# A change to a kernel

A Trainium2 kernel in raw Bass. Each change is traced through the code before it is run; then its result is given, and at the end why.

## The inputs

From the reference program:

~~~python
kernel_name = 'mk_recurrent_d1_jaxref_r4_7b965c'
~~~

The reference program's inputs, by name, type and shape:

~~~text
L0_attn_x: float32 [4, 1024, 256]
L0_attn_time_mix_k: float32 [256]
L0_attn_time_mix_v: float32 [256]
L0_attn_time_mix_r: float32 [256]
L0_attn_time_decay: float32 [256]
L0_attn_time_first: float32 [256]
L0_attn_Wk: float32 [256, 256]
L0_attn_Wv: float32 [256, 256]
L0_attn_Wr: float32 [256, 256]
L0_attn_Wo: float32 [256, 256]
L0_attn_ln_w: float32 [256]
L0_attn_ln_b: float32 [256]
L0_ffn_router_weight: float32 [8, 256]
L0_ffn_correction_bias: float32 [8]
L0_ffn_w_gate: float32 [8, 256, 128]
L0_ffn_w_up: float32 [8, 256, 128]
L0_ffn_w_down: float32 [8, 128, 256]
L0_ffn_sw_gate: float32 [256, 128]
L0_ffn_sw_up: float32 [256, 128]
L0_ffn_sw_down: float32 [128, 256]
~~~

## The kernel

This version passes the check below. Parts that the changes do not touch are left out, as marked.

~~~python
from contextlib import ExitStack
import concourse.bass as bass
from concourse import mybir
F32 = mybir.dt.float32
F32R = mybir.dt.float32r
BF16 = mybir.dt.bfloat16
I32 = mybir.dt.int32
U32 = mybir.dt.uint32
ALU = mybir.AluOpType
ACT = mybir.ActivationFunctionType
AX = mybir.AxisListType
ds = bass.ds
P = 128
BATCH, SEQ, C = 4, 1024, 256
TOKENS = BATCH * SEQ
KC = C // P
EXPERTS, INNER, TOPK = 8, 128, 2
TILES = TOKENS // P
GROUP = 512
GT = GROUP // P
GROUPS = TOKENS // GROUP
ROW = C + 2
SORTED_TILES = TOKENS * TOPK // P + EXPERTS
SORTED_ROWS = SORTED_TILES * P
EW = 2 * KC * INNER + C
SHARED = EXPERTS
# ... lines 27 to 29 left out
XRING, YRING = 8, 8
def half_tiles(s):
    return (s - 5) // 2 + 1
def run_steps(eng, step, load_weights=None):
# ... lines 34 to 39 left out
            step(k * XRING + XRING + u, u + XRING, k * (XRING // 2) + half_tiles(u + XRING))
# ... lines 41 to 47 stand in the diff
    out_tiles = out.rearrange("b (j p) c -> p (b j) c", p=P)
    expert_tiles = expert_rows.rearrange("(j p k) c -> p j (k c)", p=P, k=TOPK)
    with ExitStack() as ctx:
        def sb(name, shape, dt=F32):
            return ctx.enter_context(nc.sbuf_tensor(name, shape, dt))
        def sem(name):
            return ctx.enter_context(nc.semaphore(name))
        rows = sb("rows", [P, TILES, ROW])
# ... lines 56 to 63 stand in the diff
        in_lo = sb("in_lo", [P, 2, KC * GROUP], F32R)
        mid_hi = sb("mid_hi", [P, 2, GROUP], F32R)
        mid_lo = sb("mid_lo", [P, 2, GROUP], F32R)
        xring = sb("xring", [P, XRING, ROW])
        pad_row = sb("pad_row", [P, ROW])
        dest = sb("dest", [P, XRING], U32)
        vec = sb("vec", [P, 7, KC])
        mk, mv, mr, v_decay, v_first, ln_w, ln_b = range(7)
        bias_sb = sb("bias_sb", [P, EXPERTS])
        router_f = sb("router_f", [P, KC, EXPERTS])
        decay = sb("decay", [P, KC])
        first = sb("first", [P, KC])
        stats = sb("stats", [P, TILES, 6])
        mean = sb("mean", [P, TILES])
        var = sb("var", [P, TILES])
        rstd = sb("rstd", [P, TILES])
# ... lines 80 to 83 left out
        before = sb("before", [P, P], BF16)
# ... lines 85 to 92 left out
        int_tmp = sb("int_tmp", [P, SORTED_TILES], I32)
# ... lines 94 to 101 stand in the diff
        GK = KC * GROUP
        z = scratch[:, 0:GK].rearrange("p (t c) -> p t c", t=GT)
# ... lines 104 to 120 stand in the diff
        x_norm = xring[:, :, 0:C]
        bank = ctx.enter_context(nc.psum_tensor("bank", [P, 8, GROUP], F32))
# ... lines 123 to 137 stand in the diff
        rstd2_set = sem("rstd2_set")
        xn_set, t_done, thi_set, tlo_set = sem("xn_set"), sem("t_done"), sem("thi_set"), sem("tlo_set")
        gate_done, up_done, silu_set, h_set = sem("gate_done"), sem("up_done"), sem("silu_set"), sem("h_set")
# ... lines 141 to 152 stand in the diff
        e_y_set = [sem("e_y_even_set"), sem("e_y_odd_set")]
        dest_set, scatter_ready = sem("dest_set"), sem("scatter_ready")
        part_set, routed_set, sum_set, silu_y_set = sem("part_set"), sem("routed_set"), sem("sum_set"), sem("silu_y_set")
        gated_set, out_set = sem("gated_set"), sem("out_set")
        block = ctx.enter_context(nc.Block())
        def f32(ap):
            return ap.bitcast(F32)
        @block.sync
        def _(sp):
# ... lines 162 to 171 stand in the diff
                    sp.wait_ge(dest_set, i - XRING + 1)
                sp.dma_start(xring[:, slot, :], sorted_rows[ds(i * P, P), :]).then_inc(xring_in[slot], 16)
# ... lines 174 to 201 left out
        def _(pool):
# ... lines 203 to 210 left out
            nc.gpsimd.affine_select(out=before[:], in_=ones[:], compare_op=ALU.is_gt, fill=0.0, base=0,
                                    pattern=[[1, P]], channel_multiplier=-1).then_inc(const_set, 1)
            nc.gpsimd.iota(my_place[:], pattern=[[P, SORTED_TILES]], base=0, channel_multiplier=1,
                           allow_small_or_imprecise_dtypes=True).then_inc(const_set, 1)
# ... lines 215 to 242 stand in the diff
                pool.sem_inc(scatter_ready, 1)
# ... lines 244 to 252 left out
        def _(act):
# ... lines 254 to 299 stand in the diff
                shared_group(2 * k + 2, 0, False, False)
# ... lines 301 to 307 stand in the diff
            nc.scalar.activation(first[:], vec[:, v_first, :], ACT.Exp).then_inc(params_set, 1)
            def set_z(g):
                for t in range(GT):
                    nc.scalar.mul(z[:, t, :], rows[:, g * GT + t, 0:C], rstd2[:, ds(g * GT + t, 1)]).then_inc(z_set, 1)
            def set_xt(g, b):
                act.wait_ge(zt_done, g + 1)
# ... lines 314 to 361 stand in the diff
                if has(0):
# ... lines 363 to 372 left out
                if has(2):
# ... lines 374 to 376 left out
                    nc.scalar.copy(mid_hi[:, u % 2, 0:INNER], bank[:, 4 + u % 2, 0:INNER]).then_inc(e_hhi_set, 1)
                if has(3) and (u - 3) % 2 == 0:
                    act.wait_ge(e_down_done, s - 2)
# ... lines 380 to 387 stand in the diff
                for t in range(GT):
                    nc.scalar.mul(y_pair[:, b, t, 0:C], y_pair[:, b, t, 0:C],
                                  weight1[:, ds(g * GT + t, 1)]).then_inc(part_set, 1)
# ... lines 391 to 485 left out
        def _(dve):
            steps = [0]
            def link(ins):
                steps[0] += 1
                ins.then_inc(dve_step, 1)
                dve.wait_ge(dve_step, steps[0])
# ... lines 492 to 507 left out
            def inverse_root(to, n):
# ... lines 509 to 513 left out
                link(nc.vector.tensor_tensor(to[:], to[:], tmp_b[:], ALU.mult))
            nc.vector.tensor_scalar(tmp_a[:], var[:], LN_EPS, None, ALU.add).then_inc(var_eps, 1)
            inverse_root(rstd, 1)
# ... lines 517 to 559 stand in the diff
            t_lo(0, 0)
            shared_group(0, 0, True, False)
            with dve.Fori(0, (GROUPS - 4) // 2) as k:
                shared_group(2 * k + 1, 1, False, False)
                shared_group(2 * k + 2, 0, False, False)
# ... lines 565 to 641 stand in the diff
                if has(0):
                    dve.wait_ge(e_hi_set, s + 1)
                    nc.vector.tensor_tensor(in_lo[:, u % 2, 0:C], bank[:, u % 2, 0:C], f32(in_hi[:, u % 2, 0:C]),
# ... lines 645 to 667 left out
            def gate_group(g, b):
# ... lines 669 to 675 left out
                nc.vector.tensor_tensor(flat, flat, shared_out[:, ds(g * GT * C, GT * C)], ALU.add).then_inc(sum_set, 1)
                dve.wait_ge(silu_y_set, g + 1)
                nc.vector.tensor_tensor(acc, acc, rows[:, ds(g * GT, GT), 0:C], ALU.mult).then_inc(gated_set, 1)
                dve.wait_ge(gated_set, g + 1)
                nc.vector.tensor_tensor(x_again[:, b], x_again[:, b], acc, ALU.add).then_inc(out_set, 1)
                dve.wait_ge(out_set, g + 1)
            with dve.Fori(0, GROUPS // 2) as k:
                for b in range(2):
                    gate_group(2 * k + b, b)
        @block.tensor
        def _(pe):
            pe.wait_ge(const_set, 6)
            def product(out_ap, hi_l, lo_l, hi_r, lo_r, first_, last_, lolo=False):
                nc.tensor.matmul(out_ap, hi_l, hi_r, start=first_, stop=False)
                nc.tensor.matmul(out_ap, hi_l, lo_r, start=False, stop=False)
                if lolo:
                    nc.tensor.matmul(out_ap, lo_l, lo_r, start=False, stop=False)
                return nc.tensor.matmul(out_ap, lo_l, hi_r, start=False, stop=last_)
            def transposes(g, b):
                pe.wait_ge(xn_set, GT * (g + 1))
                for k in range(KC):
                    for t in range(GT):
                        mm = nc.tensor.transpose(bank[:, k, t * P:(t + 1) * P],
                                                 x_norm[:, b * GT + t, k * P:(k + 1) * P], ident[:])
                mm.then_inc(t_done, 1)
            def gate_up(g, b):
                pe.wait_ge(thi_set, g + 1)
                pe.wait_ge(tlo_set, g + 1)
                for n, done in ((0, gate_done), (1, up_done)):
                    for k in range(KC):
                        cols = slice((2 * k + n) * INNER, (2 * k + n + 1) * INNER)
                        tok = slice(k * GROUP, (k + 1) * GROUP)
                        mm = product(bank[:, 2 + n, :], wx_hi[:, SHARED, cols], wx_lo[:, SHARED, cols],
                                     in_hi[:, b, tok], in_lo[:, b, tok], k == 0, k == KC - 1)
                    mm.then_inc(done, 1)
# ... lines 711 to 720 left out
            def logits(g, b, first_):
                if not first_:
                    pe.wait_ge(logit_read, g)
                for t in range(GT):
                    for k in range(KC):
                        tok = slice(k * GROUP + t * P, k * GROUP + (t + 1) * P)
                        mm = product(bank[:, 4, t * EXPERTS:(t + 1) * EXPERTS], in_hi[:, b, tok], in_lo[:, b, tok],
                                     wr_hi[:, k, :], wr_lo[:, k, :], k == 0, k == KC - 1, lolo=True)
                mm.then_inc(logit_done, 1)
            def shared_group(g, b, first_, last_):
                if not last_:
                    pe.wait_ge(thi_set, g + 1)
# ... lines 733 to 747 stand in the diff
                shared_group(2 * k + 2, 0, False, False)
# ... lines 749 to 754 left out
            def z_transposes(g):
                pe.wait_ge(z_set, GT * (g + 1))
                for k in range(KC):
# ... lines 758 to 823 stand in the diff
            weights_of = {}
# ... lines 825 to 829 left out
            def step(s, u, half, peeled=False):
                def has(d):
                    return not peeled or 0 <= s - d < SORTED_TILES
                if has(0):
                    slot = u % XRING
# ... lines 835 to 868 left out
def kernel(**inputs):
# ... lines 870 to 872 left out
    given = {name.removeprefix("L0_"): np.asarray(a) for name, a in inputs.items()}
    def chunks(a):
        return a.reshape(KC, P, -1).transpose(1, 0, 2)
# ... lines 876 to 890 stand in the diff
    args = [nc.dram_tensor(name, a.shape, F32, kind="ExternalInput").ap() for name, a in arrays.items()]
# ... lines 892 to 895 left out
~~~

## The check

Each version is built for the chip and then run in the instruction-level simulator with its race detector on. The run must end, and the outputs must be finite and agree with the reference within bounds. A version can fail by a data race, a semaphore race, a deadlock, NaN or inf, wrong values, a read of memory that it has not written, or a refusal by the build. The simulator fills memory that was never written with NaN and refuses most reads of bytes that still belong to an earlier tile.

## Change 1, to the kernel above

~~~diff
--- before.py
+++ after.py
@@ -41,7 +41,7 @@
     load_weights and load_weights(SORTED_TILES - 3, SORTED_TILES - 3, 3)
     for s in range(SORTED_TILES, SORTED_TILES + 3):
         step(s, s, half_tiles(s), True)
-def gated_time_mix_kernel(nc, x, vectors, bias, router, attn_w, w_gate, w_up, w_down, out):
+def gated_time_mix_kernel(nc, x, vectors, bias, router, wk_wo, wr_wv, expert_w, out):
     sorted_rows = nc.dram_tensor("sorted_rows", [SORTED_ROWS, ROW], F32).ap()
     expert_rows = nc.dram_tensor("expert_rows", [TOKENS * TOPK, C], F32).ap()
     x_tiles = x.rearrange("b (j p) c -> p (b j) c", p=P)
@@ -56,8 +56,9 @@
         shared_out = sb("shared_out", [P, TILES * C])
         wx_hi = sb("wx_hi", [P, EXPERTS + 1, EW], F32R)
         wx_lo = sb("wx_lo", [P, EXPERTS + 1, EW], F32R)
-        wa_hi = sb("wa_hi", [P, 4, KC, C], F32R)
-        wa_lo = sb("wa_lo", [P, 4, KC, C], F32R)
+        wa_hi = sb("wa_hi", [P, 2, KC, C], F32R)
+        wa_lo = sb("wa_lo", [P, 2, KC, C], F32R)
+        wa = sb("wa", [P, 2, KC, C])
         wr_hi = sb("wr_hi", [P, KC, EXPERTS], F32R)
         wr_lo = sb("wr_lo", [P, KC, EXPERTS], F32R)
         in_hi = sb("in_hi", [P, 2, KC * GROUP], F32R)
@@ -94,8 +95,8 @@
         last_s = sb("last_s", [P, KC])
         scratch = sb("scratch", [P, 8196])
         shared_end = TILES * C
-        attn_stage = shared_out[:, shared_end - 4 * KC * C:shared_end].rearrange(
-            "p (w k c) -> p w k c", w=4, k=KC)
+        attn_stage = shared_out[:, shared_end - 2 * KC * C:shared_end].rearrange(
+            "p (w k c) -> p w k c", w=2, k=KC)
         stage = scratch[:, 0:9 * EW].rearrange("p (e w) -> p e w", e=9)
         silu_g = scratch[:, 9 * EW:9 * EW + GROUP]
         h_shared = scratch[:, 9 * EW + GROUP:9 * EW + 2 * GROUP]
@@ -104,17 +105,19 @@
         xt = [scratch[:, GK + h * KC * (GROUP + 1):GK + (h + 1) * KC * (GROUP + 1)].rearrange(
             "p (k t) -> p k t", k=KC) for h in range(2)]
         at = GK + 2 * KC * (GROUP + 1)
-        diff = scratch[:, at:at + GK]
-        mixed = scratch[:, at + GK:at + 2 * GK]
-        s_state = scratch[:, at + 2 * GK:at + 3 * GK]
-        rwkv = scratch[:, at + 3 * GK:at + 4 * GK]
+        diff = [scratch[:, at:at + GK], sb("diff_odd", [P, GK])[:]]
+        mix_k = scratch[:, at + GK:at + 2 * GK]
+        rwkv = scratch[:, at + 2 * GK:at + 3 * GK]
+        y_new = scratch[:, at + 3 * GK:at + 4 * GK]
         r_gate = scratch[:, at + 4 * GK:at + 5 * GK]
+        xring_flat = xring[:].rearrange("p r c -> p (r c)")
+        mix_r, mix_v = xring_flat[:, 0:GK], xring_flat[:, GK:2 * GK]
         ET = EXPERTS * TILES
-        route_tmp = [scratch[:, at + n * ET:at + (n + 1) * ET] for n in range(16)]
+        route_tmp = [scratch[:, at + GK + n * ET:at + GK + (n + 1) * ET] for n in range(15)]
         logit = scratch[:, 9 * EW + 2 * GROUP:9 * EW + 2 * GROUP + ET]
         silu_t = scratch[:, 7172:7172 + 2 * INNER].rearrange("p (b i) -> p b i", b=2)
         h_t = scratch[:, 7172 + 2 * INNER:7172 + 4 * INNER].rearrange("p (b i) -> p b i", b=2)
-        yring = scratch[:, 5 * GK:5 * GK + YRING * C].rearrange("p (r c) -> p r c", r=YRING)
+        yring = scratch[:, 0:YRING * C].rearrange("p (r c) -> p r c", r=YRING)
         y_pair = scratch[:, 0:4 * GK].rearrange("p (b t c) -> p b t c", b=2, t=GT)
         x_again = scratch[:, 4 * GK:6 * GK].rearrange("p (b t c) -> p b t c", b=2, t=GT)
         acc = scratch[:, 6 * GK:7 * GK].rearrange("p (t c) -> p t c", t=GT)
@@ -123,15 +126,16 @@
         x_in = [sem(f"x_in{c}") for c in range(4)]
         rows_kept = sem("rows_kept")
         vec_in, router_in, shared_in = sem("vec_in"), sem("router_in"), sem("shared_in")
-        attn_in, experts_in = sem("attn_in"), sem("experts_in")
+        attn_in, experts_in, wa_in = sem("attn_in"), sem("experts_in"), sem("wa_in")
         pads_out = sem("pads_out")
         scattered = [sem(f"scattered{g}") for g in range(GROUPS)]
         xring_in = [sem(f"xring_in{r}") for r in range(XRING)]
         yring_out = [sem(f"yring_out{r}") for r in range(YRING)]
         y_in = [sem(f"y_in{b}") for b in range(2)]
         out_out = [sem(f"out_out{b}") for b in range(2)]
-        pad_set, const_set = sem("pad_set"), sem("const_set")
-        attn_hi_set, experts_hi_set, expert_lo_set = sem("attn_hi_set"), sem("experts_hi_set"), sem("expert_lo_set")
+        pad_set, const_set, edge_zero = sem("pad_set"), sem("const_set"), sem("edge_zero")
+        attn_hi_set, attn_lo_set = sem("attn_hi_set"), sem("attn_lo_set")
+        experts_hi_set, experts_lo_set = sem("experts_hi_set"), sem("experts_lo_set")
         shared_w_set, params_set = sem("shared_w_set"), sem("params_set")
         dve_step = sem("dve_step")
         var_eps, root_set, norm_set = sem("var_eps"), sem("root_set"), sem("norm_set")
@@ -141,12 +145,15 @@
         hhi_set, hlo_set, down_done, down_free = sem("hhi_set"), sem("hlo_set"), sem("down_done"), sem("down_free")
         logit_done, logit_read = sem("logit_done"), sem("logit_read")
         score_set, chosen_set, counted, places_set = sem("score_set"), sem("chosen_set"), sem("counted"), sem("places_set")
-        rows_scattered = sem("rows_scattered")
-        z_set, zt_done, xt_set, mixed_set = sem("z_set"), sem("zt_done"), sem("xt_set"), sem("mixed_set")
-        mixhi_set, mixlo_set, k_done, v_done = sem("mixhi_set"), sem("mixlo_set"), sem("k_done"), sem("v_done")
-        r_done, r_set, edge_set, diff_set = sem("r_done"), sem("r_set"), sem("edge_set"), sem("diff_set")
+        z_set, zt_done, xt_set = sem("z_set"), sem("zt_done"), sem("xt_set")
+        edge_set, diff_set = sem("edge_set"), sem("diff_set")
+        mix_k_set, mix_r_set, mix_v_set = sem("mix_k_set"), sem("mix_r_set"), sem("mix_v_set")
+        k_hi_set, k_lo_set, k_done = sem("k_hi_set"), sem("k_lo_set"), sem("k_done")
+        r_done, r_set, v_done = sem("r_done"), sem("r_set"), sem("v_done")
         scan_set, k_read, v_read, rwkv_set = sem("scan_set"), sem("k_read"), sem("v_read"), sem("rwkv_set")
-        rwhi_set, rwlo_set, y_done, s_set = sem("rwhi_set"), sem("rwlo_set"), sem("y_done"), sem("s_set")
+        rwhi_set, rwlo_set, y_done = sem("rwhi_set"), sem("rwlo_set"), sem("y_done")
+        last_set = sem("last_set")
+        y_copied, s_set = sem("y_copied"), sem("s_set")
         e_t_done, e_hi_set, e_lo_set, e_gu_done = sem("e_t_done"), sem("e_hi_set"), sem("e_lo_set"), sem("e_gu_done")
         e_silu_set, e_h_set, e_ht_done = sem("e_silu_set"), sem("e_h_set"), sem("e_ht_done")
         e_hhi_set, e_hlo_set, e_down_done = sem("e_hhi_set"), sem("e_hlo_set"), sem("e_down_done")
@@ -162,10 +169,20 @@
             for c in range(4):
                 n = TILES // 4
                 sp.dma_start(rows[:, c * n:(c + 1) * n, 0:C], x_tiles[:, c * n:(c + 1) * n, :]).then_inc(x_in[c], 16)
+                if c == 0:
+                    sp.dma_start(stage[:, SHARED], expert_w[:, SHARED]).then_inc(shared_in, 16)
+            sp.dma_start(attn_stage, wk_wo).then_inc(attn_in, 16)
+            for e in range(0, EXPERTS, 4):
+                sp.dma_start(stage[:, e:e + 4], expert_w[:, e:e + 4]).then_inc(experts_in, 16)
+            sp.dma_start(wa[:], wr_wv).then_inc(wa_in, 16)
             sp.wait_ge(pad_set, 3)
+            sp.wait_ge(wa_in, 16)
             sp.dma_start(sorted_rows.rearrange("(i p) c -> p i c", p=P),
                          pad_row[:].unsqueeze(1).to_broadcast([P, SORTED_TILES, ROW])).then_inc(pads_out, 16)
-            sp.wait_ge(rows_scattered, GROUPS)
+            for g in range(GROUPS):
+                sp.wait_ge(scattered[g], 16 * TOPK * GT)
+            sp.wait_ge(r_done, 2 * GROUPS)
+            sp.wait_ge(v_done, 2 * GROUPS)
             def load_sorted(i, slot, reused):
                 if reused:
                     sp.wait_ge(e_t_done, i - XRING + 1)
@@ -215,28 +232,44 @@
             nc.gpsimd.iota(tile_no[:], pattern=[[1, SORTED_TILES]], base=0, channel_multiplier=0,
                            allow_small_or_imprecise_dtypes=True).then_inc(const_set, 1)
             pool.wait_ge(attn_hi_set, 1)
-            nc.gpsimd.tensor_tensor(wa_lo[:], attn_stage, f32(wa_hi[:]), ALU.subtract).then_inc(expert_lo_set, 1)
-            with pool.Fori(0, GROUPS // 2) as k:
-                for b in range(2):
-                    pool.wait_ge(xn_set, 2 * k * GT + (b + 1) * GT)
-                    nc.gpsimd.tensor_copy(rows[:, ds(2 * k * GT + b * GT, GT), 0:C],
-                                          x_norm[:, b * GT:(b + 1) * GT, :]).then_inc(rows_kept, 1)
-                    pool.wait_ge(experts_hi_set, 2)
-                    nc.gpsimd.tensor_tensor(wx_lo[:, ds(2 * k + b, 1)], stage[:, ds(2 * k + b, 1)],
-                                            f32(wx_hi[:, ds(2 * k + b, 1)]), ALU.subtract).then_inc(expert_lo_set, 1)
+            nc.gpsimd.tensor_tensor(wa_lo[:], attn_stage, f32(wa_hi[:]), ALU.subtract).then_inc(attn_lo_set, 1)
+            with pool.Fori(0, EXPERTS) as e:
+                pool.wait_ge(experts_hi_set, e + 1)
+                nc.gpsimd.tensor_tensor(wx_lo[:, ds(e, 1)], stage[:, ds(e, 1)],
+                                        f32(wx_hi[:, ds(e, 1)]), ALU.subtract).then_inc(experts_lo_set, 1)
+            def difference(g):
+                b = g % 2
+                pool.wait_ge(xt_set, 2 * g + 2)
+                if g >= 2:
+                    pool.wait_ge(mix_v_set, 2 * g - 2)
+                if b == 1:
+                    nc.gpsimd.tensor_copy(xt[1][:, :, 0:1], xt[0][:, :, GROUP:GROUP + 1]).then_inc(edge_set, 1)
+                    pool.wait_ge(edge_set, g // 2 + 1)
+                nc.gpsimd.tensor_tensor(diff[b].rearrange("p (k t) -> p k t", k=KC), xt[b][:, :, 1:GROUP + 1],
+                                        xt[b][:, :, 0:GROUP], ALU.subtract).then_inc(diff_set, 1)
+            def add_y(g):
+                pool.wait_ge(scattered[g], 16 * TOPK * GT)
+                pool.wait_ge(y_copied, 2 * g + 2)
+                row = rows[:, g * GT:(g + 1) * GT, 0:C]
+                nc.gpsimd.tensor_tensor(row, y_new.rearrange("p (t c) -> p t c", t=GT), row,
+                                        ALU.add).then_inc(s_set, 1)
+            pool.wait_ge(edge_zero, 1)
+            difference(0)
+            difference(1)
             pool.wait_ge(pads_out, 16)
             pool.wait_ge(places_set, 3)
+            pool.wait_ge(rows_kept, GROUPS)
             for g in range(GROUPS):
                 for t in range(g * GT, (g + 1) * GT):
                     for place in (place1, place2):
                         nc.gpsimd.indirect_dma_start(
                             sorted_rows, bass.IndirectOffsetOnAxis(ap=place[:, t:t + 1], axis=0),
                             rows[:, t, :], None).then_inc(scattered[g], 16)
+                if 1 <= g < GROUPS - 1:
+                    difference(g + 1)
                 if g >= 1:
-                    pool.wait_ge(scattered[g - 1], 16 * TOPK * GT)
-                    pool.sem_inc(rows_scattered, 1)
-            pool.wait_ge(scattered[GROUPS - 1], 16 * TOPK * GT)
-            pool.sem_inc(rows_scattered, 1)
+                    add_y(g - 1)
+            add_y(GROUPS - 1)
             def scatter(i, r, first_half):
                 pool.wait_ge(e_y_set[r % 2], first_half)
                 pool.wait_ge(dest_set, i + 1)
@@ -254,46 +287,39 @@
             act.dma_start(vec[:], vectors).then_inc(vec_in, 16)
             act.dma_start(bias_sb[:], bias).then_inc(vec_in, 16)
             act.dma_start(router_f[:], router).then_inc(router_in, 16)
-            gu_stage = stage[:, :, 0:2 * KC * INNER].rearrange("p e (k u i) -> p e k u i", k=KC, u=2)
-            for w, sem_, e in ((8, shared_in, 9), (0, experts_in, 8)):
-                for k in range(KC):
-                    act.dma_start(gu_stage[:, w:e, k, 0], w_gate[:, w:e, k, :]).then_inc(sem_, 16)
-                    act.dma_start(gu_stage[:, w:e, k, 1], w_up[:, w:e, k, :]).then_inc(sem_, 16)
-                act.dma_start(stage[:, w:e, 2 * KC * INNER:EW], w_down[:, w:e, :]).then_inc(sem_, 16)
-                if w == 8:
-                    act.dma_start(attn_stage, attn_w).then_inc(attn_in, 16)
             act.sem_inc(down_free, 1)
             for n in range(2):
                 act.wait_ge(var_eps, n + 1)
                 nc.scalar.activation(tmp_b[:], tmp_a[:], ACT.Sqrt).then_inc(root_set, 1)
-            act.wait_ge(attn_in, 16)
-            nc.scalar.copy(wa_hi[:], attn_stage).then_inc(attn_hi_set, 1)
-            act.wait_ge(experts_in, 16 * (2 * KC + 1))
-            for part in range(2):
-                e = slice(4 * part, 4 * part + 4)
-                nc.scalar.copy(wx_hi[:, e], stage[:, e]).then_inc(experts_hi_set, 1)
             def t_hi(g, b):
                 act.wait_ge(t_done, g + 1)
                 nc.scalar.copy(in_hi[:, b, :], bank[:, 0:2, :]).then_inc(thi_set, 1)
             def shared_group(g, b, first_, last_):
-                act.wait_ge(gate_done, g + 1)
-                if not first_:
-                    act.wait_ge(h_set, g)
-                nc.scalar.activation(silu_g, bank[:, 2, :], ACT.Silu).then_inc(silu_set, 1)
                 if not last_:
                     if not first_:
                         act.wait_ge(logit_done, g)
                         act.wait_ge(up_done, g)
                     t_hi(g + 1, 1 - b)
+                act.wait_ge(xn_set, g * GT + GT)
+                nc.scalar.copy(rows[:, ds(g * GT, GT), 0:C], x_norm[:, b * GT:(b + 1) * GT, :]).then_inc(rows_kept, 1)
+                act.wait_ge(gate_done, g + 1)
+                if not first_:
+                    act.wait_ge(h_set, g)
+                nc.scalar.activation(silu_g, bank[:, 2, :], ACT.Silu).then_inc(silu_set, 1)
+                if first_:
+                    act.wait_ge(experts_in, 32)
+                nc.scalar.copy(wx_hi[:, ds(g, 1)], stage[:, ds(g, 1)]).then_inc(experts_hi_set, 1)
                 act.wait_ge(h_set, g + 1)
                 nc.scalar.copy(mid_hi[:, b, :], h_shared).then_inc(hhi_set, 1)
                 if not first_:
                     shared_store(g - 1)
             def shared_store(g):
                 act.wait_ge(down_done, g + 1)
-                act.wait_ge(expert_lo_set, 1)
+                act.wait_ge(attn_lo_set, 1)
                 nc.scalar.copy(shared_out[:, ds(g * GT * C, GT * C)], bank[:, 5:7, :]).then_inc(down_free, 1)
             t_hi(0, 0)
+            act.wait_ge(attn_in, 16)
+            nc.scalar.copy(wa_hi[:], attn_stage).then_inc(attn_hi_set, 1)
             shared_group(0, 0, True, False)
             with act.Fori(0, (GROUPS - 2) // 2) as k:
                 shared_group(2 * k + 1, 1, False, False)
@@ -301,7 +327,7 @@
             shared_group(GROUPS - 1, 1, False, True)
             shared_store(GROUPS - 1)
             act.wait_ge(logit_read, GROUPS)
-            act.wait_ge(expert_lo_set, 1 + EXPERTS)
+            act.wait_ge(experts_lo_set, EXPERTS)
             nc.scalar.activation(route_tmp[1], logit, ACT.Sigmoid).then_inc(score_set, 1)
             act.wait_ge(vec_in, 32)
             nc.scalar.activation(decay[:], vec[:, v_decay, :], ACT.Sigmoid).then_inc(params_set, 1)
@@ -314,48 +340,59 @@
                 for k in range(KC):
                     nc.scalar.activation(xt[b][:, k, 1:GROUP + 1], bank[:, k, :], ACT.Identity,
                                          bias=vec[:, ln_b, k:k + 1], scale=vec[:, ln_w, k:k + 1]).then_inc(xt_set, 1)
-            def mix_hi(q, slot):
-                act.wait_ge(mixed_set, 2 * q + 2)
-                nc.scalar.copy(in_hi[:, slot, :], mixed).then_inc(mixhi_set, 1)
+            def k_hi(g):
+                act.wait_ge(mix_k_set, 2 * g + 2)
+                nc.scalar.copy(in_hi[:, 0, :], mix_k).then_inc(k_hi_set, 1)
             def rwkv_hi(g):
-                act.wait_ge(rwkv_set, g + 1)
-                nc.scalar.copy(mid_hi[:], rwkv).then_inc(rwhi_set, 1)
-            def mix_group(g, b, first_, last_):
-                if not first_:
-                    act.wait_ge(r_done, 2 * g)
-                mix_hi(3 * g, (3 * b) % 2)
-                if not last_:
-                    if not first_:
-                        act.wait_ge(mixed_set, 6 * g)
+                for k in range(KC):
+                    act.wait_ge(rwkv_set, 2 * g + k + 1)
+                    nc.scalar.copy(mid_hi[:, k, :], rwkv[:, k * GROUP:(k + 1) * GROUP]).then_inc(rwhi_set, 1)
+            def gate_r(g, k):
+                act.wait_ge(r_done, 2 * g + k + 1)
+                nc.scalar.activation(r_gate[:, k * GROUP:(k + 1) * GROUP], bank[:, 6, :],
+                                     ACT.Sigmoid).then_inc(r_set, 1)
+            def copy_y(g, pair, first_):
+                act.wait_ge(y_done, 2 * g + pair + 1)
+                if pair == 0 and not first_:
+                    act.wait_ge(s_set, g)
+                nc.scalar.copy(y_new[:, pair * GROUP:(pair + 1) * GROUP],
+                               bank[:, 7 if pair == 0 else 0, :]).then_inc(y_copied, 1)
+            def mix_group(g, b, before_=True, before2=True, after1=True, after2=True):
+                if after1:
+                    if before_:
+                        act.wait_ge(mix_v_set, 2 * g)
                     set_xt(g + 1, 1 - b)
-                    if last_ is not None:
-                        set_z(g + 2)
-                if not first_:
+                if before_:
                     rwkv_hi(g - 1)
-                    act.wait_ge(v_done, g)
-                mix_hi(3 * g + 1, (3 * b + 1) % 2)
-                for k in range(KC):
-                    act.wait_ge(r_done, 2 * g + k + 1)
-                    nc.scalar.activation(r_gate[:, k * GROUP:(k + 1) * GROUP], bank[:, 6, :],
-                                         ACT.Sigmoid).then_inc(r_set, 1)
-                act.wait_ge(k_done, g + 1)
-                mix_hi(3 * g + 2, (3 * b + 2) % 2)
+                if after2:
+                    set_z(g + 2)
+                gate_r(g, 0)
+                if before_:
+                    copy_y(g - 1, 0, not before2)
+                gate_r(g, 1)
+                if after1:
+                    act.wait_ge(k_done, g + 1)
+                    k_hi(g + 1)
+                if before_:
+                    copy_y(g - 1, 1, not before2)
             act.wait_ge(rstd2_set, 1)
-            act.wait_ge(expert_lo_set, 1 + EXPERTS)
-            act.wait_ge(hlo_set, GROUPS)
+            act.wait_ge(rows_kept, GROUPS)
             set_z(0)
             set_xt(0, 0)
+            act.wait_ge(zt_done, 1)
             set_z(1)
             act.wait_ge(logit_done, GROUPS)
-            act.wait_ge(up_done, GROUPS)
-            mix_group(0, 0, True, False)
+            k_hi(0)
+            mix_group(0, 0, before_=False, before2=False)
+            mix_group(1, 1, before2=False)
             with act.Fori(0, (GROUPS - 4) // 2) as k:
-                mix_group(2 * k + 1, 1, False, False)
-                mix_group(2 * k + 2, 0, False, False)
-            mix_group(GROUPS - 3, 1, False, False)
-            mix_group(GROUPS - 2, 0, False, None)
-            mix_group(GROUPS - 1, 1, False, True)
+                mix_group(2 * k + 2, 0)
+                mix_group(2 * k + 3, 1)
+            mix_group(GROUPS - 2, 0, after2=False)
+            mix_group(GROUPS - 1, 1, after1=False, after2=False)
             rwkv_hi(GROUPS - 1)
+            for pair in range(2):
+                copy_y(GROUPS - 1, pair, False)
             def step(s, u, half, peeled=False):
                 def has(d):
                     return not peeled or 0 <= s - d < SORTED_TILES
@@ -380,8 +417,7 @@
                     if has(3 + YRING):
                         act.wait_ge(yring_out[(u - 3) % YRING], 2 * (s - 3 - (u - 3) % YRING))
                     nc.scalar.copy(yring[:, (u - 3) % YRING, :], bank[:, 6, 0:C]).then_inc(e_y_set[0], 1)
-            act.wait_ge(v_done, GROUPS)
-            act.wait_ge(y_done, 2 * GROUPS)
+            act.wait_ge(v_done, 2 * GROUPS)
             run_steps(act, step)
             def gate_group(g, b):
                 act.wait_ge(y_in[b], 16 * g + 32 - 16 * b)
@@ -517,43 +553,48 @@
             link(nc.vector.tensor_tensor(tmp_a[:], var[:], rstd[:], ALU.mult))
             link(nc.vector.tensor_tensor(tmp_a[:], tmp_a[:], rstd[:], ALU.mult))
             link(nc.vector.tensor_scalar(tmp_a[:], tmp_a[:], LN_EPS, None, ALU.add))
-            def set_xn(g, b, reused=True):
+            def set_xn(g, b, tiles=range(GT), reused=True):
                 if reused:
                     dve.wait_ge(t_done, g - 1)
                     dve.wait_ge(rows_kept, g - 1)
-                for t in range(GT):
-                    nc.vector.tensor_scalar(x_norm[:, b * GT + t, :], rows[:, g * GT + t, 0:C], mean[:, ds(g * GT + t, 1)], rstd[:, ds(g * GT + t, 1)],
+                for t in tiles:
+                    nc.vector.tensor_scalar(x_norm[:, b * GT + t, :], rows[:, g * GT + t, 0:C],
+                                            mean[:, ds(g * GT + t, 1)], rstd[:, ds(g * GT + t, 1)],
                                             ALU.subtract, ALU.mult).then_inc(xn_set, 1)
             def t_lo(g, b):
                 dve.wait_ge(thi_set, g + 1)
                 nc.vector.tensor_tensor(in_lo[:, b, :], bank[:, 0:2, :].rearrange("p a c -> p (a c)"),
                                         f32(in_hi[:, b, :]), ALU.subtract).then_inc(tlo_set, 1)
             def shared_group(g, b, first_, last_, xn_ahead=True):
+                if not last_:
+                    if not first_:
+                        dve.wait_ge(logit_done, g)
+                        dve.wait_ge(up_done, g)
+                    t_lo(g + 1, 1 - b)
+                if xn_ahead:
+                    set_xn(g + 2, b, range(0, GT // 2))
                 dve.wait_ge(silu_set, g + 1)
                 dve.wait_ge(up_done, g + 1)
                 if not first_:
-                    dve.wait_ge(hhi_set, g)
                     dve.wait_ge(hlo_set, g)
                 nc.vector.tensor_tensor(h_shared, bank[:, 3, :], silu_g, ALU.mult).then_inc(h_set, 1)
-                if not last_:
-                    if not first_:
-                        dve.wait_ge(logit_done, g)
-                    t_lo(g + 1, 1 - b)
+                if xn_ahead:
+                    set_xn(g + 2, b, range(GT // 2, GT))
                 dve.wait_ge(hhi_set, g + 1)
+                if not first_:
+                    dve.wait_ge(down_done, g)
                 nc.vector.tensor_tensor(mid_lo[:, b, :], h_shared, f32(mid_hi[:, b, :]),
                                         ALU.subtract).then_inc(hlo_set, 1)
                 dve.wait_ge(logit_done, g + 1)
                 nc.vector.tensor_copy(
                     logit.rearrange("p (e t) -> p e t", e=EXPERTS)[:, :, ds(g * GT, GT)],
                     bank[:, 4, 0:GT * EXPERTS].rearrange("p (t e) -> p e t", e=EXPERTS)).then_inc(logit_read, 1)
-                if xn_ahead:
-                    set_xn(g + 2, b)
-            set_xn(0, 0, False)
-            set_xn(1, 1, False)
+            set_xn(0, 0, reused=False)
+            set_xn(1, 1, reused=False)
             dve.sem_inc(var_eps, 1)
             inverse_root(rstd2, 2)
             dve.sem_inc(rstd2_set, 1)
-            dve.wait_ge(shared_in, 16 * (2 * KC + 1))
+            dve.wait_ge(shared_in, 16)
             link(nc.vector.tensor_copy(wx_hi[:, SHARED], stage[:, SHARED]))
             nc.vector.tensor_tensor(wx_lo[:, SHARED], stage[:, SHARED], f32(wx_hi[:, SHARED]),
                                     ALU.subtract).then_inc(shared_w_set, 1)
@@ -565,77 +606,73 @@
             shared_group(GROUPS - 3, 1, False, False)
             shared_group(GROUPS - 2, 0, False, False, xn_ahead=False)
             shared_group(GROUPS - 1, 1, False, True, xn_ahead=False)
+            dve.wait_ge(experts_lo_set, EXPERTS)
+            nc.vector.memset(xt[0][:, :, 0:1], 0.0).then_inc(edge_zero, 1)
             route(dve, link)
             dve.wait_ge(params_set, 2)
-            link(nc.vector.memset(xt[0][:, :, 0:1], 0.0))
-            def mixture(g, b, m, first_):
-                q, slot = 3 * g + m, (3 * b + m) % 2
-                which = (mk, mr, mv)[m]
-                if not (first_ and m == 0):
-                    dve.wait_ge(mixhi_set, q)
-                    dve.wait_ge(mixlo_set, q)
+            def mixture(to, done, which, g, b):
                 for k in range(KC):
                     cols = slice(k * GROUP, (k + 1) * GROUP)
-                    nc.vector.scalar_tensor_tensor(mixed[:, cols], diff[:, cols], vec[:, which, k:k + 1],
-                                                   xt[b][:, k, 0:GROUP], ALU.mult, ALU.add).then_inc(mixed_set, 1)
-                dve.wait_ge(mixhi_set, q + 1)
-                nc.vector.tensor_tensor(in_lo[:, slot, :], mixed, f32(in_hi[:, slot, :]),
-                                        ALU.subtract).then_inc(mixlo_set, 1)
-            def differences(g, b, odd_count):
-                dve.wait_ge(xt_set, 2 * g + 2)
-                if b == 1:
-                    nc.vector.tensor_copy(xt[1][:, :, 0:1], xt[0][:, :, GROUP:GROUP + 1]).then_inc(edge_set, 1)
-                    dve.wait_ge(edge_set, odd_count)
-                nc.vector.tensor_tensor(diff.rearrange("p (k t) -> p k t", k=KC), xt[b][:, :, 1:GROUP + 1],
-                                        xt[b][:, :, 0:GROUP], ALU.subtract).then_inc(diff_set, 1)
-                dve.wait_ge(diff_set, g + 1)
-            def after_projection(g, b):
+                    nc.vector.scalar_tensor_tensor(to[:, cols], diff[b][:, cols], vec[:, which, k:k + 1],
+                                                   xt[b][:, k, 0:GROUP], ALU.mult, ALU.add).then_inc(done, 1)
+            def k_lo(g):
+                dve.wait_ge(k_hi_set, g + 1)
+                nc.vector.tensor_tensor(in_lo[:, 0, :], mix_k, f32(in_hi[:, 0, :]),
+                                        ALU.subtract).then_inc(k_lo_set, 1)
+            def finish_rwkv(g):
+                for k in range(KC):
+                    dve.wait_ge(k_read, 2 * g + k + 1)
+                    dve.wait_ge(v_done, 2 * g + k + 1)
+                    cols = slice(k * GROUP, (k + 1) * GROUP)
+                    nc.vector.tensor_tensor(rwkv[:, cols], rwkv[:, cols], bank[:, 4 + k, :],
+                                            ALU.mult).then_inc(v_read, 1)
+                for k in range(KC):
+                    dve.wait_ge(v_read, 2 * g + k + 1)
+                    dve.wait_ge(r_set, 2 * g + k + 1)
+                    cols = slice(k * GROUP, (k + 1) * GROUP)
+                    nc.vector.tensor_tensor(rwkv[:, cols], rwkv[:, cols], r_gate[:, cols],
+                                            ALU.mult).then_inc(rwkv_set, 1)
+                for k in range(KC):
+                    dve.wait_ge(rwhi_set, 2 * g + k + 1)
+                    nc.vector.tensor_tensor(mid_lo[:, k, :], rwkv[:, k * GROUP:(k + 1) * GROUP],
+                                            f32(mid_hi[:, k, :]), ALU.subtract).then_inc(rwlo_set, 1)
+            def scan(g, b, before_):
+                if before_:
+                    dve.wait_ge(rwlo_set, 2 * g)
                 dve.wait_ge(k_done, g + 1)
                 for k in range(KC):
                     cols = slice(k * GROUP, (k + 1) * GROUP)
-                    nc.vector.tensor_tensor_scan(s_state[:, cols], decay[:, k:k + 1].to_broadcast([P, GROUP]),
+                    nc.vector.tensor_tensor_scan(rwkv[:, cols], decay[:, k:k + 1].to_broadcast([P, GROUP]),
                                                  bank[:, 2 + k, :], 0.0 if b == 0 else last_s[:, k:k + 1],
                                                  ALU.mult, ALU.add).then_inc(scan_set, 1)
+                dve.wait_ge(scan_set, 2 * g + 2)
+                nc.vector.tensor_copy(last_s[:], rwkv.rearrange("p (k t) -> p k t", k=KC)[:, :, GROUP - 1]).then_inc(last_set, 1)
+                dve.wait_ge(last_set, g + 1)
                 for k in range(KC):
                     cols = slice(k * GROUP, (k + 1) * GROUP)
-                    dve.wait_ge(scan_set, 2 * g + k + 1)
-                    nc.vector.scalar_tensor_tensor(rwkv[:, cols], s_state[:, cols], first[:, k:k + 1],
+                    nc.vector.scalar_tensor_tensor(rwkv[:, cols], rwkv[:, cols], first[:, k:k + 1],
                                                    bank[:, 2 + k, :], ALU.mult, ALU.add).then_inc(k_read, 1)
-                nc.vector.tensor_copy(last_s[:], s_state.rearrange("p (k t) -> p k t", k=KC)[:, :, GROUP - 1])
-                dve.wait_ge(k_read, 2 * g + 2)
-                dve.wait_ge(v_done, g + 1)
-                nc.vector.tensor_tensor(rwkv, rwkv, bank[:, 4:6, :].rearrange("p a c -> p (a c)"),
-                                        ALU.mult).then_inc(v_read, 1)
-                dve.wait_ge(v_read, g + 1)
-                dve.wait_ge(r_set, 2 * g + 2)
-                nc.vector.tensor_tensor(rwkv, rwkv, r_gate, ALU.mult).then_inc(rwkv_set, 1)
-                dve.wait_ge(rwhi_set, g + 1)
-                nc.vector.tensor_tensor(mid_lo[:].rearrange("p a c -> p (a c)"), rwkv,
-                                        f32(mid_hi[:].rearrange("p a c -> p (a c)")),
-                                        ALU.subtract).then_inc(rwlo_set, 1)
-            def add_y(g):
-                dve.wait_ge(rows_scattered, g + 1)
-                for pair in range(2):
-                    dve.wait_ge(y_done, 2 * g + pair + 1)
-                    row = rows[:, ds(g * GT + 2 * pair, 2), 0:C]
-                    nc.vector.tensor_tensor(row, bank[:, 7 if pair == 0 else 0, :].rearrange(
-                        "p (t c) -> p t c", t=2), row, ALU.add).then_inc(s_set, 1)
-            def mix_group(g, b, first_, odd_count=None):
-                differences(g, b, odd_count)
-                mixture(g, b, 0, first_)
-                if not first_:
-                    after_projection(g - 1, 1 - b)
-                mixture(g, b, 1, first_)
-                if not first_:
-                    add_y(g - 1)
-                mixture(g, b, 2, first_)
-            mix_group(0, 0, True)
+            def mix_group(g, b, before_=True, after1=True):
+                if before_:
+                    finish_rwkv(g - 1)
+                scan(g, b, before_)
+                mixture(mix_v, mix_v_set, mv, g, b)
+                if after1:
+                    dve.wait_ge(diff_set, g + 2)
+                    mixture(mix_k, mix_k_set, mk, g + 1, 1 - b)
+                    dve.wait_ge(r_done, 2 * g + 2)
+                    mixture(mix_r, mix_r_set, mr, g + 1, 1 - b)
+                    k_lo(g + 1)
+            dve.wait_ge(diff_set, 1)
+            mixture(mix_k, mix_k_set, mk, 0, 0)
+            mixture(mix_r, mix_r_set, mr, 0, 0)
+            k_lo(0)
+            mix_group(0, 0, before_=False)
             with dve.Fori(0, (GROUPS - 2) // 2) as k:
-                mix_group(2 * k + 1, 1, False, k + 1)
-                mix_group(2 * k + 2, 0, False)
-            mix_group(GROUPS - 1, 1, False, GROUPS // 2)
-            after_projection(GROUPS - 1, 1)
-            add_y(GROUPS - 1)
+                mix_group(2 * k + 1, 1)
+                mix_group(2 * k + 2, 0)
+            mix_group(GROUPS - 1, 1, after1=False)
+            finish_rwkv(GROUPS - 1)
             def step(s, u, half, peeled=False):
                 def has(d):
                     return not peeled or 0 <= s - d < SORTED_TILES
@@ -733,15 +770,14 @@
                     pe.wait_ge(tlo_set, g + 1)
                     transposes(g + 1, 1 - b)
                 if not first_:
+                    pe.wait_ge(silu_set, g)
+                    pe.wait_ge(h_set, g)
+                gate_up(g, b)
+                if not first_:
                     down(g - 1, 1 - b)
                 logits(g, b, first_)
-                if not last_:
-                    pe.wait_ge(silu_set, g + 1)
-                    pe.wait_ge(h_set, g + 1)
-                    gate_up(g + 1, 1 - b)
             transposes(0, 0)
             pe.wait_ge(shared_w_set, 2)
-            gate_up(0, 0)
             shared_group(0, 0, True, False)
             with pe.Fori(0, (GROUPS - 2) // 2) as k:
                 shared_group(2 * k + 1, 1, False, False)
@@ -758,66 +794,76 @@
                     for t in range(GT):
                         mm = nc.tensor.transpose(bank[:, k, t * P:(t + 1) * P], z[:, t, k * P:(k + 1) * P], ident[:])
                 mm.then_inc(zt_done, 1)
-            def project(w, d, bank_no, slot):
+            def project_k(d):
                 for k in range(KC):
                     cols = slice(d * P, (d + 1) * P)
                     tok = slice(k * GROUP, (k + 1) * GROUP)
-                    mm = product(bank[:, bank_no, :], wa_hi[:, w, k, cols], wa_lo[:, w, k, cols],
-                                 in_hi[:, slot, tok], in_lo[:, slot, tok], k == 0, k == KC - 1)
+                    mm = product(bank[:, 2 + d, :], wa_hi[:, 0, k, cols], wa_lo[:, 0, k, cols],
+                                 in_hi[:, 0, tok], in_lo[:, 0, tok], k == 0, k == KC - 1)
                 return mm
-            def mixture_ready(q):
-                pe.wait_ge(mixhi_set, q + 1)
-                pe.wait_ge(mixlo_set, q + 1)
-            def y_out(g):
-                pe.wait_ge(rwhi_set, g + 1)
-                pe.wait_ge(rwlo_set, g + 1)
-                for pair in range(2):
-                    for t in range(2):
-                        for k in range(KC):
-                            tok = slice((2 * pair + t) * P, (2 * pair + t + 1) * P)
-                            mm = product(bank[:, 7 if pair == 0 else 0, t * C:(t + 1) * C],
-                                         mid_hi[:, k, tok], mid_lo[:, k, tok],
-                                         wa_hi[:, 3, k, :], wa_lo[:, 3, k, :], k == 0, k == KC - 1)
-                    mm.then_inc(y_done, 1)
-            def mix_group(g, b, first_, last_):
-                if not last_:
+            def project(w, d, bank_no, mixed):
+                for k in range(KC):
+                    mm = nc.tensor.matmul(bank[:, bank_no, :], wa[:, w, k, d * P:(d + 1) * P],
+                                          mixed[:, k * GROUP:(k + 1) * GROUP], start=k == 0, stop=k == KC - 1)
+                return mm
+            def y_out(g, pair):
+                for t in range(2):
+                    for k in range(KC):
+                        tok = slice((2 * pair + t) * P, (2 * pair + t + 1) * P)
+                        mm = product(bank[:, 7 if pair == 0 else 0, t * C:(t + 1) * C],
+                                     mid_hi[:, k, tok], mid_lo[:, k, tok],
+                                     wa_hi[:, 1, k, :], wa_lo[:, 1, k, :], k == 0, k == KC - 1)
+                mm.then_inc(y_done, 1)
+            def mix_group(g, b, before_=True, before2=True, after1=True):
+                if before2:
+                    pe.wait_ge(y_copied, 2 * g - 2)
+                if after1:
                     pe.wait_ge(xt_set, 2 * g + 2)
                     z_transposes(g + 1)
-                mixture_ready(3 * g)
-                if not first_:
+                pe.wait_ge(k_hi_set, g + 1)
+                pe.wait_ge(k_lo_set, g + 1)
+                if before_:
                     pe.wait_ge(k_read, 2 * g)
                 for d in range(KC):
-                    mm = project(0, d, 2 + d, (3 * b) % 2)
+                    mm = project_k(d)
                 mm.then_inc(k_done, 1)
-                if not first_:
-                    if not last_:
-                        pe.wait_ge(xt_set, 2 * g + 4)
-                    y_out(g - 1)
-                mixture_ready(3 * g + 1)
                 for d in range(KC):
-                    if not (first_ and d == 0):
+                    pe.wait_ge(mix_r_set, 2 * g + 2)
+                    if d == 1 or before_:
                         pe.wait_ge(r_set, 2 * g + d)
-                    mm = project(2, d, 6, (3 * b + 1) % 2)
-                    mm.then_inc(r_done, 1)
-                mixture_ready(3 * g + 2)
-                if not first_:
-                    pe.wait_ge(v_read, g)
+                    project(0, d, 6, mix_r).then_inc(r_done, 1)
+                    if before_:
+                        if d == 0:
+                            pe.wait_ge(rwhi_set, 2 * g)
+                            pe.wait_ge(rwlo_set, 2 * g)
+                        elif after1:
+                            pe.wait_ge(xt_set, 2 * g + 4)
+                        y_out(g - 1, d)
+                pe.wait_ge(mix_v_set, 2 * g + 2)
+                if before_:
+                    pe.wait_ge(v_read, 2 * g)
                 for d in range(KC):
-                    mm = project(1, d, 4 + d, (3 * b + 2) % 2)
-                mm.then_inc(v_done, 1)
+                    project(1, d, 4 + d, mix_v).then_inc(v_done, 1)
             z_transposes(0)
-            pe.wait_ge(expert_lo_set, 1)
+            pe.wait_ge(attn_lo_set, 1)
+            pe.wait_ge(wa_in, 16)
             pe.wait_ge(logit_read, GROUPS)
             pe.wait_ge(down_free, GROUPS + 1)
-            mix_group(0, 0, True, False)
-            with pe.Fori(0, (GROUPS - 2) // 2) as k:
-                mix_group(2 * k + 1, 1, False, False)
-                mix_group(2 * k + 2, 0, False, False)
-            mix_group(GROUPS - 1, 1, False, True)
-            y_out(GROUPS - 1)
-            pe.wait_ge(s_set, 2 * GROUPS)
+            mix_group(0, 0, before_=False, before2=False)
+            mix_group(1, 1, before2=False)
+            with pe.Fori(0, (GROUPS - 4) // 2) as k:
+                mix_group(2 * k + 2, 0)
+                mix_group(2 * k + 3, 1)
+            mix_group(GROUPS - 2, 0)
+            mix_group(GROUPS - 1, 1, after1=False)
+            pe.wait_ge(rwhi_set, 2 * GROUPS)
+            pe.wait_ge(rwlo_set, 2 * GROUPS)
+            pe.wait_ge(y_copied, 2 * GROUPS - 2)
+            for pair in range(2):
+                y_out(GROUPS - 1, pair)
+            pe.wait_ge(y_copied, 2 * GROUPS)
             pe.wait_ge(places_set, 4)
-            pe.wait_ge(expert_lo_set, 1 + EXPERTS)
+            pe.wait_ge(experts_lo_set, EXPERTS)
             wx_hi_flat = wx_hi[:].rearrange("p e w -> p (e w)")
             wx_lo_flat = wx_lo[:].rearrange("p e w -> p (e w)")
             tile_regs = [pe.alloc_register(f"weights_of_{j}") for j in range(XRING + 2)]
@@ -876,15 +922,15 @@
     vectors = np.stack([given["attn_" + n].reshape(KC, P).T for n in
                         ("time_mix_k", "time_mix_v", "time_mix_r", "time_decay", "time_first", "ln_w", "ln_b")], 1)
     experts = [np.concatenate([given["ffn_w_" + n], given["ffn_sw_" + n][None]]) for n in ("gate", "up", "down")]
+    gate_up = np.stack([w.reshape(EXPERTS + 1, KC, P, INNER) for w in experts[0:2]], 3).transpose(2, 0, 1, 3, 4)
     arrays = {
         "x": given["attn_x"],
         "vectors": vectors,
         "bias": np.broadcast_to(given["ffn_correction_bias"], (P, EXPERTS)),
         "router": chunks(given["ffn_router_weight"].T),
-        "attn_w": np.stack([chunks(given["attn_" + n].T) for n in ("Wk", "Wv", "Wr", "Wo")], 1),
-        "w_gate": experts[0].reshape(EXPERTS + 1, KC, P, INNER).transpose(2, 0, 1, 3),
-        "w_up": experts[1].reshape(EXPERTS + 1, KC, P, INNER).transpose(2, 0, 1, 3),
-        "w_down": experts[2].transpose(1, 0, 2),
+        "wk_wo": np.stack([chunks(given["attn_" + n].T) for n in ("Wk", "Wo")], 1),
+        "wr_wv": np.stack([chunks(given["attn_" + n].T) for n in ("Wr", "Wv")], 1),
+        "expert_w": np.concatenate([gate_up.reshape(P, EXPERTS + 1, -1), experts[2].transpose(1, 0, 2)], 2),
     }
     arrays = {name: np.ascontiguousarray(a) for name, a in arrays.items()}
     nc = bacc.Bacc("TRN2", target_bir_lowering=False, num_devices=1)
~~~

### Trace

1. Diff in order.
 - Signature and host: `wk_wo`, `wr_wv`, `expert_w` replace four arrays.
 - `wa_hi`/`wa_lo` drop from 4 to 2 weights; new `wa` (F32) and `diff_odd`.
 - The scratch map changes: `diff`, `mix_k`, `rwkv`, `y_new`, `route_tmp`, `yring`; `mix_r`/`mix_v` go in `xring`.
 - Semaphores are renamed; `rows_scattered` is gone.
 - SP: weight loads move here, with new waits before the `xring` loads.
 - Pool: expert residuals, `difference`, `add_y`.
 - Act: keeps `rows`, rounds experts, `copy_y`, new order.
 - DVE: new shared order; per-half `finish_rwkv`, in-place `scan`.
 - PE: `gate_up` moves; r and v become single F32 matmuls; `y_out` is split.

2. Space: `wa_hi` and `wa_lo` each lose 4096 bytes per partition; `wa` and `diff_odd` each add 4096. Net growth is zero.

3. Scratch map, in floats: EW=768, so stage is 0..6912, `silu_g` 6912..7424, `h_shared` 7424..7936, `logit` 7936..8192. `at`=1024+2052=3076. diff[0] is 3076..4100, mix_k ..5124, rwkv ..6148, y_new ..7172, r_gate ..8196. `route_tmp` is 4100..7940, so its entry 14 touches the first 4 columns of `logit`. Is `logit` still needed then? Its printed reader is the Sigmoid into `route_tmp[1]`, which feeds `score_set`; the routing body is left out, but it works from scores. `mix_r` and `mix_v` need 2048 of xring's 8*258=2064 columns.

4. Host layout: `gate_up` becomes (P,9,KC,2,INNER), then C columns of down. PE's `cols` start at (2k+n)*INNER, which matches. `wk_wo` index 0 is K and 1 is O; `wr_wv` 0 is R and 1 is V; the uses agree.

5. Weight staging: `shared_in` 16 is one DMA; `experts_in` 32 is both DMAs' full total. Act rounds expert g in group g (8 experts, 8 groups), and Pool subtracts after `experts_hi_set` e+1. Could `shared_store(7)`, columns 7168..8192, overwrite `attn_stage`? `act.wait_ge(attn_lo_set, 1)` closes it.

6. Shared phase, g=1: PE waits thi/tlo 2, transposes group 2, waits silu/h 1, then gate_up(1), down(0), logits(1). Act's `t_hi(2)` waits logit_done 1, up_done 1 and t_done 3. DVE does t_lo(2), then set_xn(3), which waits t_done 2 and rows_kept 2. Act's rows copy waits only xn_set 8 after t_hi(2), so no cycle forms. Dropping the `hhi_set` wait before `h_shared` is covered, since DVE waited hhi_set for g-1 before its previous mid_lo. The mid_lo write waits `down_done` g, and down(g-1) precedes logits(g). g=7 skips t_hi on Act, t_lo and set_xn on DVE, and the transposes on PE.

7. Entry to attention: DVE clears column 0 of `xt[0]` after experts_lo_set 8, so Pool is finished with stage. Act's set_z follows the same count. k_hi(0) waits logit_done 8, and gate_up(7) precedes that on PE. PE matmuls complete in order by the Trainium skill's TensorE page.

8. `difference(g)`: diff[b] is reused after mix_v_set 2g-2, which is mix_v(g-2). For odd g the edge copy reads `xt[0]` column 512. Can set_xt(g+1) overwrite it first? Its direct wait, mix_v_set 2g, does not cover the copy. However, Act ran k_hi(g) in the previous mix_group; that needs mix_k(g), which DVE starts only after diff_set g+1, after the edge copy. Checked at g=1 and g=3, this closes.

9. Rings on DVE and Act: mix_r(g+1) waits r_done 2g+2. mix_v(g) follows finish_rwkv(g-1), which waits v_done 2g. mix_k is rewritten after k_hi_set. k_hi(g+1) waits k_done g+1 before touching in_hi slot 0. `r_gate` is rewritten after rwkv_set 2g. `scan` in place waits rwlo_set 2g, saves last_s after scan_set 2g+2, waits last_set, then updates in place; each read-after-write has its own wait.

10. PSUM: bank 0 serves z_transposes and y pair 1. PE group g waits y_copied 2g-2 before the transposes, and xt_set 2g+4 before y_out(g-1,1). At g=7 no transposes run, and xt_set 16 was awaited at g=6. The tail waits y_copied 14. Bank 6 waits r_set, banks 4 and 5 v_read 2g, banks 2 and 3 k_read 2g. No collision appears.

11. Deadlock, g=4: Pool does the scatter of 4, difference(5) (xt_set 12 from the start of Act's group 4; mix_v_set 8), then add_y(3) (y_copied 8). Act's copy_y(3,0) waits s_set 3, which is add_y(2), in Pool's iteration 3. k_hi(5) needs difference(5), which precedes add_y(3). At the start, difference(1) needs xt_set 4: Act's set_z(1) waits zt_done 1, then group 0's set_xt runs. The last trip is add_y(7) after y_copied 16, with no later wait on `s_set` on Act. No cycle.

12. Rows and xring: add_y(g) waits scattered[g] 128 before writing rows the scatter reads, and set_z(g) long precedes y_copied. SP waits every scattered count plus r_done 16 and v_done 16 before loading over mix_r/mix_v. `yring` at 0..2048 lies over z and xt[0]; Act's v_done 16 closes their readers.

13. The removed `pe.wait_ge(s_set, 2 * GROUPS)`: s_set 8, from Pool's add_y(7), has no printed waiter. DVE later reads `rows` and writes `acc` (6144..7168) over `y_new`. Is that ordered? The path is Pool's queue after add_y(7), its scatters, then the reload through `y_in`. The Trainium skill's GPSIMD page warns that consecutive Pool instructions are no barrier between cores, so the order rests on whether a later Pool instruction's completion enters that chain. The dest producer and reload lines are left out. Act's yring writes, which would be truly concurrent, no longer touch y_new.

14. Forecast: counts, layouts and ring guards agree, and the fp32 matmuls on `wa` are legal SBUF operands. The riskiest new access is DVE's final use of rows/y_new after add_y(7), held only by the Pool-to-scatter-to-`y_in` chain; a data race there is the main alternative. Among fully printed accesses the riskiest is the xt[0] edge, closed by `act.wait_ge(mix_k_set, 2 * g + 2)`. A pass is the likelier result.

Verdict before the run: it passes the check (chance of passing: 69 in 100).

### Result

The version failed with a data race.

~~~text
RaceCondition: Single-core race (core 0)
WRITE(scratch) without proper synchronization with prior op READ(scratch) which is Pool instruction #107, but this WRITE is only synchronized with Pool instructions through #106.
Prior Instruction I-558 :  PL TensorTensor wait:S[y_copied]>=16 out=[dt.float32@rows_set+7224:[[8256, 128], [258, 4], [1, 256]]] in=[dt.float32@scratch_set+6148:[[8196, 128], [1, 1024]], dt.float32@rows_set+7224:[[8256, 128], [258, 4], [1, 256]]] op=AluOpType.add  update:S[s_set]++1
Current Instruction I-2311 : DVE TensorScalarPtr out=[dt.float32@scratch_set+6144:[[8196, 128], [1, 256]]] in=[dt.float32@scratch_set+256:[[8196, 128], [1, 256]], dt.float32@weight2_set:R[DVE_tmp_2314][[32, 128], [1, 1]], dt.float32@scratch_set:[[8196, 128], [1, 256]]] op0=AluOpType.mult reverse0=False op1=AluOpType.add reverse1=False apply_transpose=False is_tensor_scalar_addr=False is_scalar_tensor_tensor=True is_tensor_tensor_scan=False negate_second_output=False  update:S[routed_set]++1
~~~

## Trying a fix

Step 13 found it. I-558 is `add_y(7)` on Pool (`y_copied` 16), reading `y_new` at 6148..7172; I-2311 on DVE writes 256 floats of `acc` at 6144, known synchronized only through Pool #106. DVE needs `s_set` 8 before `gate_group`, which also orders `rows`.

~~~diff
--- before.py
+++ after.py
@@ -717,4 +717,5 @@
                 nc.vector.tensor_tensor(x_again[:, b], x_again[:, b], acc, ALU.add).then_inc(out_set, 1)
                 dve.wait_ge(out_set, g + 1)
+            dve.wait_ge(s_set, GROUPS)
             with dve.Fori(0, GROUPS // 2) as k:
                 for b in range(2):
~~~

`s_set` rises once per `add_y` on completion, so 8 means that all eight have finished reading `y_new` and writing `rows`. `add_y(7)` needs only `scattered[7]` and `y_copied` 16, both independent of `gate_group`, so no cycle arises, and no space is added. The fault showed at the first `acc` write, so only the last phase is untried; its remaining risk lies in left-out lines. A pass is likely. Chance of passing: 88 in 100.

The patched version passed the check.

The run confirms that one wait on `s_set` clears the race in this check; the patched version was not run on a chip. It cures the fault: DVE's first `acc` write needs the last `add_y` finished, so waiting for all eight adds no order beyond need. It keeps the whole change and gives up only the overlap of `add_y(7)` with `gate_group`, which was the fault. Another place would be the spot on PE where the removed `pe.wait_ge(s_set, 2 * GROUPS)` stood, now with the count 8; whether that order reaches DVE rests partly on left-out lines of the expert phase, and it was not tried.

## Why change 1 failed

What decides is the rule on the Trainium skill's GPSIMD page: a Pool completion holds back what waits on the instruction's semaphore, not the next Pool instruction, so a later issue does not prove it.

Before the change `add_y` ran on DVE itself and read PSUM; the scratch under `acc` was in that phase mostly `rwkv`, whose last Act read DVE's `rwhi_set` wait covered.

On a chip nothing printed guarantees the order, but the whole expert phase lies between, so harm there is unclear.

The trace in hindsight. Step 13 found the missing wait, the buffer and both engines: "s_set 8, from Pool's add_y(7), has no printed waiter". It then let the Pool, scatter and `y_in` chain stand as a possible order, and step 14 forecast a pass on it. The assumption not tested was that Pool work issued after `add_y(7)` carries its completion.

The printed code gave no support for this. What follows there is `scatter`, whose visible waits are on `e_y_set` and `dest_set`, and `pool.sem_inc(scatter_ready, 1)`; none waits on `s_set`. The rule cited in step 13 itself should have turned the forecast. The test to apply was to look for a wait on `s_set` for 8, which the patched version adds.

Recounts of steps 3, 5, 8 and 11 hold.

To carry over. When a change moves a block to Pool and drops the final wait on its semaphore, check that its last increment, or one on a later Pool compute instruction, is awaited, or that Pool drains and a later signal of Pool is awaited, before another engine reuses the buffers it read or wrote; DMAs issued later from Pool, with no Pool wait covering the block or drain in between, do not stand in for that wait.
